# A change to a kernel

A Trainium2 kernel in raw Bass. Each change is traced through the code before it is run; then its result is given, and at the end why.

## The inputs

From the reference program:

~~~python
kernel_name = 'mk_xattn_ffn_d2_seqx_r4_d69b72'
~~~

The reference program's inputs, by name, type and shape:

~~~text
x: float32 [2, 512, 1024]
ctx_4096: float32 [2, 1024, 1024]
mask_SxS2_bk0: bool [512, 1024]
L0_xattn_w_q: float32 [1024, 1024]
L0_xattn_w_k: float32 [256, 1024]
L0_xattn_w_v: float32 [256, 1024]
L0_xattn_w_out: float32 [1024, 1024]
L0_ffn_W_base: float32 [1024, 1024]
L0_ffn_b_base: float32 [1024]
L0_ffn_enc0: float32 [32, 1024]
L0_ffn_enc1: float32 [8, 1024]
L0_ffn_coefs0: float32 [3, 1024, 32]
L0_ffn_coefs1: float32 [3, 1024, 8]
L0_ffn_mask0: bool [3, 1024, 32]
L0_ffn_mask1: bool [3, 1024, 8]
L1_xattn_x1_scale: float32 [1]
L1_xattn_x1_zp: float32 [1]
L1_xattn_x2_scale: float32 [1]
L1_xattn_x2_zp: float32 [1]
L1_ffn_W_res: float32 [16, 1024]
L1_ffn_W_pre: float32 [4, 1024]
L1_ffn_W_post: float32 [4, 1024]
L1_ffn_H_res_base: float32 [4, 4]
L1_ffn_H_pre_base: float32 [4]
L1_ffn_H_post_base: float32 [4]
L1_ffn_gate: float32 [1]
L1_ffn_W_branch: float32 [256, 256]
~~~

## The kernel

This version passes the check below. Parts that the changes do not touch are left out, as marked.

~~~python
from contextlib import ExitStack
import numpy as np
import concourse.bass as bass
import concourse.mybir as mybir
F32 = mybir.dt.float32
F32R = mybir.dt.float32r
BF16 = mybir.dt.bfloat16
U8 = mybir.dt.uint8
ALU = mybir.AluOpType
ACT = mybir.ActivationFunctionType
AX = mybir.AxisListType
ds = bass.ds
P = 128
B, S, D = 2, 512, 1024
# ... lines 15 to 18 left out
HEADS, GROUPS, DH = 32, 8, 32
HPG = HEADS // GROUPS
BG = B * GROUPS
KVT = GROUPS * DH // P
QT = S // P
NK = S2 // P
# ... lines 25 to 42 left out
def stage_a(nc, x, ctx_in, ctxT, w_q, w_k, w_v, quant, QHd, QLd, KHd, KLd, Vd, Q2d):
    with ExitStack() as stack:
        def sb(name, shape, dt=F32):
            return stack.enter_context(nc.sbuf_tensor(name, shape, dt))
        def sem(name):
            return stack.enter_context(nc.semaphore(name))
# ... lines 49 to 56 left out
        vst = XS[:, 5:7, :].rearrange("p a n -> p (a n)").rearrange("p (g k d) -> p g k d", g=GROUPS, k=NK)
# ... lines 58 to 70 left out
        psT = stack.enter_context(nc.psum_tensor("a_psT", [P, 2, KT, P], F32))
# ... lines 72 to 86 left out
        turned = sem("a_turned")
# ... lines 88 to 109 left out
        for w in range(KT, NW):
# ... lines 111 to 114 left out
            if kv_rows(w)[0] == 0:
                for c in (2 * (w - KT) + NK, 2 * (w - KT) + NK + 1):
# ... lines 117 to 127 left out
        def _(sp):
# ... lines 129 to 132 left out
            sp.wait_ge(turned, NT)
# ... lines 134 to 170 left out
            for t in (KT - 2, KT - 1):
                load_kv(t + 2)
                load_ctx(t + 2)
                store_q2(t % 2, t, slice(t * P, (t + 1) * P))
                store_queries(t)
            for what, i, n in order:
                if what == "w" and i + 1 < NW:
                    load_kv(i + 1)
                elif what == "c":
                    if i + 2 < 2 * NK:
                        load_ctx(i + 2)
                    store_q2(i % 2, i, slice(i * P, (i + 1) * P))
                elif what == "mm" and kv_rows(i)[1] is w_k:
                    b, _, r = kv_rows(i)
                    rows = slice(b * GROUPS * DH + r * P, b * GROUPS * DH + (r + 1) * P)
                    cols = slice(n * HALF, (n + 1) * HALF)
                    store(2 * i + n + 1 + 4, n, KHd[rows, cols], KLd[rows, cols])
                elif what == "v" and kv_rows(i)[2] == KVT - 1:
# ... lines 189 to 192 left out
            for u in range(2):
                sp.wait_ge(stored[u], 32 + 32 * (KT + B * KVT))
                sp.wait_ge(q2_stored[u], 16 + 16 * NK)
# ... lines 196 to 202 left out
        def _(pe):
            def turn(src, n_minus_one, slot):
                if n_minus_one is not None:
                    pe.wait_ge(split, n_minus_one)
                for k in range(KT):
                    last = pe.transpose(psT[:, slot, k, :], src[:, k * P:(k + 1) * P], ident[:])
                last.then_inc(turned, 1)
            def product(w_slot, mh, ml, n, slot):
                cols = slice(n * HALF, (n + 1) * HALF)
# ... lines 212 to 224 left out
            for what, i, n in order:
                if what == "mm":
                    ctx_tiles = NK if kv_rows(i)[0] == 0 else 2 * NK
# ... lines 228 to 232 left out
                elif what == "v":
# ... lines 234 to 236 left out
        def _(act):
# ... lines 238 to 242 left out
            for t in range(NT + LAG):
# ... lines 244 to 246 left out
                if t >= LAG:
                    c = t - LAG
                    hi_part(XTh[:, :, c * P:(c + 1) * P], psT[:, c % 2, :, :], turned, c + 1)
# ... lines 250 to 262 left out
            for what, i, n in order:
# ... lines 264 to 266 left out
                elif what == "c":
                    hi_part(XTh[:, :, (i - NK) * P:(i - NK + 1) * P], tile_view(ctst, i % 2), ct_in[i % 2],
                            16 * (i // 2 + 1))
                elif what == "mm" and kv_rows(i)[1] is w_k:
# ... lines 271 to 274 left out
        def _(dve):
# ... lines 276 to 283 left out
            for t in range(NT + LAG):
# ... lines 285 to 290 left out
                if 1 <= t <= NT:
                    c = slice(t - 1, t)
# ... lines 293 to 297 left out
                if t >= LAG:
                    c = slice((t - LAG) * P, (t - LAG + 1) * P)
                    lo_part(XTl[:, :, c], XTh[:, :, c].bitcast(F32), psT[:, (t - LAG) % 2, :, :], t - LAG + 1)
# ... lines 301 to 305 left out
                dve.wait_ge(q_scaled, c + 1)
                dve.tensor_scalar(qy[:, u, :], qy[:, u, :], QMAX, QMIN, ALU.min, ALU.max).then_inc(q_step, 1)
                dve.wait_ge(q_step, c * 2 + 4)
                dve.wait_ge(q2_stored[u], stores)
                dve.tensor_scalar(q2[:, u, :], qy[:, u, :], ROUND, -(ROUND + QMID), ALU.add, ALU.add
                                  ).then_inc(q_step, 1)
            def store_lo(hi_count, slot, ps_slot, scale):
                dve.wait_ge(mm_hi, hi_count)
                dve.scalar_tensor_tensor(out=ol[:, slot, :], in0=psM[:, ps_slot, :], scalar=scale,
                                         in1=oh[:, slot, :].bitcast(F32), op0=ALU.mult,
                                         op1=ALU.subtract).then_inc(mm_free, 1)
            with dve.Fori(0, KT // 2) as j:
                for u in range(2):
                    t = j * 2 + u
                    lo_part(WTl[:, 1 - u, :, :], WTh[:, 1 - u, :, :].bitcast(F32), tile_view(wst, 1 - u),
                            t * 2 + (NT + 2))
                    store_lo(t * 2 + 1, 0, 2 * u, inv_root)
                    lo_part(CTl[:, :, ds(t * P, P)], CTh[:, :, ds(t * P, P)].bitcast(F32), tile_view(ctst, u),
                            t * 2 + (NT + 3))
                    quantise(t, u, j * 16 + 16)
                    store_lo(t * 2 + 2, 1, 2 * u + 1, inv_root)
            hi_tiles, k_halves = NT + 1 + 2 * KT, 2 * KT
            values = 0
            for what, i, n in order:
                if what == "w":
                    hi_tiles += 1
                    lo_part(WTl[:, i % 2, :, :], WTh[:, i % 2, :, :].bitcast(F32), tile_view(wst, i % 2), hi_tiles)
                elif what == "c":
                    hi_tiles += 1
                    c = slice((i - NK) * P, (i - NK + 1) * P)
                    lo_part(XTl[:, :, c], XTh[:, :, c].bitcast(F32), tile_view(ctst, i % 2), hi_tiles)
                    quantise(i, i % 2, 16 * (i // 2 + 1))
                elif what == "mm" and kv_rows(i)[1] is w_k:
                    k_halves += 1
                    store_lo(k_halves, n, (2 * i + n) % 4, 1.0)
                elif what == "mm":
                    m = 2 * i + n
                    dve.wait_ge(mm_done, m + 1)
                    dve.tensor_copy(vT[:, n * HALF:(n + 1) * HALF], psM[:, m % 4, :]).then_inc(mm_free, 1)
                else:
                    b, _, r = kv_rows(i)
                    values += 1
                    dve.wait_ge(turned, NT + values)
                    if b == 1:
                        dve.wait_ge(v_stored, 16)
                    gs = slice(r * HPG, (r + 1) * HPG)
                    dve.tensor_copy(vst[:, gs, :, :].rearrange("p g k d -> p k g d"),
                                    psT[:, n % 2, :, :].rearrange("p k (g d) -> p k g d", g=HPG)
                                    ).then_inc(split, 1)
        @block.gpsimd
        def _(pool):
            identity(pool, ident, setup)
            pool.memset(eps[:], LN_EPS).then_inc(setup, 1)
            pool.dma_start(qs[:, 0:1], quant[2].partition_broadcast(P)).then_inc(par, 16)
            pool.dma_start(qs[:, 1:2], quant[3].partition_broadcast(P)).then_inc(par, 16)
            for t in range(NT):
                pool.wait_ge(scales_ready, t + 1)
                if t >= 2:
                    pool.wait_ge(turned, t - 1)
                pool.tensor_scalar(xn[:, t % 2, :], XS[:, t, :], rstd[:, t:t + 1], nmr[:, t:t + 1],
                                   ALU.mult, ALU.add).then_inc(xn_ready, 1)
            pool.wait_ge(par_ready, 1)
            def scale(c, u, c_loads):
                pool.wait_ge(c_in[u], c_loads)
                pool.wait_ge(q_step, c * 2 + 1)
                pool.sem_inc(waited, 1)
                pool.tensor_scalar(qy[:, u, :], cst[:, u, :], qinv[:, 0:1], qs[:, 1:2], ALU.mult, ALU.add
                                   ).then_inc(q_scaled, 1)
            with pool.Fori(0, NK) as j:
                for u in range(2):
                    scale(j * 2 + u, u, j * 16 + 16)
def stage_b(nc, mask, QHd, QLd, KHd, KLd, Vd, AOd, start_early_loads=None):
    with ExitStack() as stack:
        def sb(name, shape, dt=F32):
            return stack.enter_context(nc.sbuf_tensor(name, shape, dt))
        def sem(name):
            return stack.enter_context(nc.semaphore(name))
        STEPS = QT * HPG
        BODY = 2 * STEPS
        UNIT = 2 * HPG
# ... lines 386 to 392 stand in the diff
        Qs = sb("b_Qs", [P, 2, HPG, S], F32R)
        Ks = sb("b_Ks", [P, 2, S2], F32R)
        Vs = sb("b_Vs", [P, 2, NK, DH])
        Sc = sb("b_Sc", [P, 4, S2])
        Pr = sb("b_Pr", [P, PR, S2])
        PT = sb("b_PT", [P, 2, NK, HPG, UQ])
        mins = sb("b_mins", [P, 4])
        sums = sb("b_sums", [P, 2, STEPS])
        rec = sb("b_rec", [P, 2, STEPS])
        Os = sb("b_Os", [P, S])
        AOs = sb("b_AOs", [P, 2, S])
        psS = stack.enter_context(nc.psum_tensor("b_psS", [P, 2, S2], F32))
        psT = stack.enter_context(nc.psum_tensor("b_psT", [P, NK, P], F32))
        psO = stack.enter_context(nc.psum_tensor("b_psO", [P, 2, S], F32))
        setup = sem("b_setup")
        mask_in = sem("b_mask_in")
        mbias_ready = sem("b_mbias")
        waited = sem("b_waited")
        qkv_in = [sem(f"b_qkv{u}") for u in range(2)]
        first_in = sem("b_first")
        scored = sem("b_scored")
        masked = sem("b_masked")
        probs = sem("b_probs")
        turned = [sem(f"b_turned{f}") for f in range(2)]
        kept = [sem(f"b_kept{f}") for f in range(2)]
        weighed = sem("b_weighed")
        rec_ready = sem("b_rec")
        spread = sem("b_spread")
        O_kept = sem("b_Okept")
        AO_ready = sem("b_AO")
        stored = [sem(f"b_stored{u}") for u in range(2)]
        block = stack.enter_context(nc.Block())
        QKV_DMAS = 9
        def queries(k):
            return slice(k // HPG % 2 * P, (k // HPG % 2 + 1) * P)
        @block.sync
        def _(sp):
            def load_scores(bg, u):
                for s4, src in enumerate((QHd, QLd, QHd, QLd)):
                    sp.dma_start(Qs[s4 * DH:(s4 + 1) * DH, u, :, :].bitcast(F32),
                                 src[ds(bg, 1)].rearrange("a (h d) q -> d (a h) q", h=HPG)).then_inc(qkv_in[u], 16)
                for s4, src in enumerate((KHd, KHd, KLd, KLd)):
                    sp.dma_start(Ks[s4 * DH:(s4 + 1) * DH, u, :].bitcast(F32),
                                 src[ds(bg * DH, DH), :]).then_inc(qkv_in[u], 16)
            def load_values(bg, u):
                sp.dma_start(Vs[:, u, :, :].rearrange("p k d -> p (k d)"),
                             Vd[ds(bg, 1)].rearrange("a p n -> p (a n)")).then_inc(qkv_in[u], 16)
            def store(bg, u):
                sp.wait_ge(AO_ready, bg + 1)
                sp.dma_start(AOd[ds(bg, 1)].rearrange("a p q -> p (a q)"), AOs[:, u, :]).then_inc(stored[u], 16)
            for s4, src in enumerate((KHd, KHd, KLd, KLd)):
                sp.dma_start(Ks[s4 * DH:(s4 + 1) * DH, 0, :].bitcast(F32), src[0:DH, :]).then_inc(first_in, 16)
            for heads, done in ((slice(0, 1), first_in), (slice(1, HPG), qkv_in[0])):
                for s4, src in enumerate((QHd, QLd, QHd, QLd)):
                    sp.dma_start(Qs[s4 * DH:(s4 + 1) * DH, 0, heads, :].bitcast(F32),
                                 src[0].rearrange("(h d) q -> d h q", h=HPG)[:, heads, :]).then_inc(done, 16)
            load_values(0, 0)
            load_scores(1, 1)
            load_values(1, 1)
            if start_early_loads:
                start_early_loads(sp)
            with sp.Fori(0, BG // 2 - 1) as it:
                for u in range(2):
                    sp.wait_ge(scored, it * BODY + (u + 1) * STEPS)
                    load_scores(it * 2 + (u + 2), u)
                    sp.wait_ge(weighed, (it * 2 + (u + 1)) * (STEPS // UNIT))
                    load_values(it * 2 + (u + 2), u)
                    store(it * 2 + u, u)
            for u in range(2):
                store(BG - 2 + u, u)
            sp.wait_ge(stored[0], 16 * (BG // 2))
            sp.wait_ge(stored[1], 16 * (BG // 2) + 16)
        @block.tensor
        def _(pe):
            def score(it, k, very_first=False):
                u, j = divmod(k, STEPS)
                qt, h = divmod(j, HPG)
                if j == 0 and not very_first:
                    pe.wait_ge(qkv_in[u], (it + 1) * (16 * QKV_DMAS))
                for n in range(2):
                    last = pe.matmul(psS[:, k % 2, n * HALF:(n + 1) * HALF], Qs[:, u, h, qt * P:(qt + 1) * P],
                                     Ks[:, u, n * HALF:(n + 1) * HALF], start=True, stop=True)
                last.then_inc(scored, 1)
            def weigh(it, k, first=False):
                u, unit, kt = (k // UNIT - 1) // 2 % 2, k // UNIT - 1, k % UNIT
                if kt == 0:
                    pe.wait_ge(kept[0], it * BODY + k)
                    pe.wait_ge(kept[1], it * BODY + k)
                    if unit % 2 == 0 and not first:
                        pe.wait_ge(AO_ready, it * 2 + (u - 1))
                cols = slice(unit % 2 * UQ, (unit % 2 + 1) * UQ)
                for h in range(HPG):
                    last = pe.matmul(psO[h * DH:(h + 1) * DH, u, cols], Vs[:, u, kt, :], PT[:, unit % 2, kt, h, :],
                                     start=(kt == 0), stop=(kt == NK - 1))
                if kt == NK - 1:
                    last.then_inc(weighed, 1)
            def spread_rec(bg, u):
                pe.wait_ge(rec_ready, bg + 1)
                pe.wait_ge(O_kept, bg + 1)
                for qt in range(QT):
                    for h in range(HPG):
                        one = rec[:, u, qt * HPG + h:qt * HPG + h + 1].to_broadcast([P, DH])
                        last = pe.matmul(psO[h * DH:(h + 1) * DH, u, qt * P:(qt + 1) * P], one, ident[:],
                                         start=True, stop=True)
                last.then_inc(spread, 1)
            def body(it, first=False, last=False):
                for k in range(BODY):
                    u, j = divmod(k, STEPS)
                    if not (last and k + 2 >= BODY):
                        pe.wait_ge(masked, it * BODY + (k + 1))
                        if k + 2 < BODY:
                            score(it, k + 2)
                        else:
                            score(it + 1, k + 2 - BODY)
                    pe.wait_ge(probs, it * BODY + (k + 1))
                    for f in range(2):
                        if f == 1 and not (first and k < UNIT):
                            weigh(it, k, first)
                        if not (first and k == 0):
                            pe.wait_ge(kept[f], it * BODY + k)
                        for kt in range(NK)[PARTS[f]]:
                            last_t = pe.transpose(psT[:, kt, :], Pr[:, k % PR, kt * P:(kt + 1) * P], ident[:])
                        last_t.then_inc(turned[f], 1)
                        if f == 0 and j == UNIT + 3 and not (first and u == 0):
                            spread_rec(it * 2 + (u - 1), 1 - u)
            pe.wait_ge(setup, 2)
            pe.wait_ge(first_in, 16 * 8)
            score(0, 0, very_first=True)
            pe.wait_ge(qkv_in[0], 16 * QKV_DMAS)
            score(0, 1)
            body(0, first=True)
            with pe.Fori(1, BG // 2 - 1) as it:
                body(it)
            body(BG // 2 - 1, last=True)
            for k in range(UNIT):
                weigh(BG // 2, k)
            spread_rec(BG - 1, 1)
        @block.scalar
        def _(act):
            def exponentials(it, k, first=False):
                act.wait_ge(masked, it * BODY + (k + 1))
                if not (first and k < PR):
                    act.wait_ge(turned[1], it * BODY + (k + 1 - PR))
                u, j = divmod(k, STEPS)
                if j == 0 and not first:
                    act.wait_ge(rec_ready, it * 2 + (u - 1))
                act.activation(Pr[:, k % PR, :], Sc[:, k % 4, :], ACT.Exp, bias=mins[:, k % 4:k % 4 + 1], scale=-1.0,
                               accum_out=sums[:, u, j:j + 1]).then_inc(probs, 1)
            def keep(it, k, first=False):
                act.wait_ge(turned[0], it * BODY + (k + 1))
                if not (first and k < 2 * UNIT):
                    if k % UNIT == 0:
                        act.wait_ge(weighed, it * (BODY // UNIT) + (k // UNIT - 1))
                act.copy(PT[:, (k // UNIT) % 2, PARTS[0], k % HPG, queries(k)], psT[:, PARTS[0], :]).then_inc(kept[0], 1)
            def keep_O(bg, u, first=False):
                act.wait_ge(weighed, (bg + 1) * (STEPS // UNIT))
                if not first:
                    act.wait_ge(AO_ready, bg)
                act.copy(Os[:], psO[:, u, :]).then_inc(O_kept, 1)
            def body(it, first=False, last=False):
                for k in range(BODY):
                    u, j = divmod(k, STEPS)
                    if k + 1 < BODY:
                        exponentials(it, k + 1, first)
                    elif not last:
                        exponentials(it + 1, 0)
                    keep(it, k, first)
                    if not (first and u == 0):
                        if j == UNIT:
                            keep_O(it * 2 + (u - 1), 1 - u, first and u == 1)
            act.dma_start(mk8[:], mask.rearrange("(t p) k -> p t k", p=P)).then_inc(mask_in, 16)
            exponentials(0, 0, True)
            body(0, first=True)
            with act.Fori(1, BG // 2 - 1) as it:
                body(it)
            body(BG // 2 - 1, last=True)
            keep_O(BG - 1, 1)
        @block.vector
        def _(dve):
            def mask_min(it, k, first=False):
                dve.wait_ge(scored, it * BODY + (k + 1))
                if not (first and k < 4):
                    dve.wait_ge(probs, it * BODY + (k - 3))
                qt = (k % STEPS) // HPG
                dve.sem_inc(waited, 1)
                dve.tensor_tensor_reduce(out=Sc[:, k % 4, :], in0=psS[:, k % 2, :], in1=mbias[:, qt, :], scale=1.0,
                                         scalar=3.4e38, op0=ALU.add, op1=ALU.min,
                                         accum_out=mins[:, k % 4:k % 4 + 1]).then_inc(masked, 1)
            def keep(it, k, first=False):
                dve.wait_ge(turned[1], it * BODY + (k + 1))
                if not (first and k < 2 * UNIT):
                    if k % UNIT == 0:
                        dve.wait_ge(weighed, it * (BODY // UNIT) + (k // UNIT - 1))
                dve.tensor_copy(PT[:, (k // UNIT) % 2, PARTS[1], k % HPG, queries(k)], psT[:, PARTS[1], :]
                                ).then_inc(kept[1], 1)
            def reciprocals(bg, u):
                dve.wait_ge(probs, (bg + 1) * STEPS)
                dve.reciprocal(rec[:, u, :], sums[:, u, :]).then_inc(rec_ready, 1)
            def normalise(bg, u, stores):
                dve.wait_ge(spread, bg + 1)
                dve.wait_ge(O_kept, bg + 1)
                if stores is not None:
                    dve.wait_ge(stored[u], stores)
                dve.tensor_tensor(AOs[:, u, :], psO[:, u, :], Os[:], ALU.mult).then_inc(AO_ready, 1)
            def body(it, first=False, last=False):
                for k in range(BODY):
                    u, j = divmod(k, STEPS)
                    if k + 2 < BODY:
                        mask_min(it, k + 2, first)
                    elif not last:
                        mask_min(it + 1, k + 2 - BODY)
                    keep(it, k, first)
                    if not (first and u == 0):
                        if j == 0:
                            reciprocals(it * 2 + (u - 1), 1 - u)
                        if j == UNIT + 5:
                            normalise(it * 2 + (u - 1), 1 - u, None if first else it * 16)
            dve.sem_inc(stored[1], 16)
            dve.sem_inc(qkv_in[0], 16 * 4)
            dve.wait_ge(mask_in, 16)
            for qt in range(QT):
                dve.tensor_scalar(mbias[:, qt, :], mk8[:, qt, :], -MASKED, MASKED, ALU.mult,
                                  ALU.add).then_inc(mbias_ready, 1)
            dve.wait_ge(mbias_ready, QT)
            mask_min(0, 0, True)
            mask_min(0, 1, True)
            body(0, first=True)
            with dve.Fori(1, BG // 2 - 1) as it:
                body(it)
            body(BG // 2 - 1, last=True)
            reciprocals(BG - 1, 1)
            normalise(BG - 1, 1, 16 * (BG // 2))
        @block.gpsimd
        def _(pool):
            identity(pool, ident, setup)
class EarlyLoads:
    def __init__(self, nc, stack, XR):
        self.XR = XR
        self.src = stack.enter_context(nc.sbuf_tensor("c_src", [P, 2, D], F32))
        self.wst = stack.enter_context(nc.sbuf_tensor("c_wst", [P, 2, D], F32))
        self.wf = stack.enter_context(nc.sbuf_tensor("c_wf", [P, KT, P], F32))
        self.low_in = stack.enter_context(nc.semaphore("c_low_in"))
        self.w_in = [stack.enter_context(nc.semaphore(f"c_w{u}")) for u in range(2)]
        part = self.src[:, 0, :]
        self.c0 = part[:, 0:EXP * KT * R0].rearrange("p (e n) -> p e n", e=EXP)
        self.c1 = part[:, EXP * KT * R0:EXP * KT * RANK].rearrange("p (e n) -> p e n", e=EXP)
        m_bytes = self.wf[:, 0:2, :].bitcast(U8).rearrange("p a n -> p (a n)")
        self.m0 = m_bytes[:, 0:EXP * KT * R0].rearrange("p (e n) -> p e n", e=EXP)
        self.m1 = m_bytes[:, EXP * KT * R0:EXP * KT * RANK].rearrange("p (e n) -> p e n", e=EXP)
        self.DMAS = 4 * EXP + 2 + 1
    def start(self, sp, w_out, enc0, enc1, coefs0, coefs1, mask0, mask1, fourier):
        done = self.low_in
        for e in range(EXP):
            sp.dma_start(self.c0[:, e, :], coefs0[e].rearrange("(p t) r -> p (t r)", t=KT)).then_inc(done, 16)
            sp.dma_start(self.c1[:, e, :], coefs1[e].rearrange("(p t) r -> p (t r)", t=KT)).then_inc(done, 16)
            sp.dma_start(self.m0[:, e, :], mask0[e].rearrange("(p t) r -> p (t r)", t=KT)).then_inc(done, 16)
            sp.dma_start(self.m1[:, e, :], mask1[e].rearrange("(p t) r -> p (t r)", t=KT)).then_inc(done, 16)
        sp.dma_start(self.src[0:R0, 1, :], enc0).then_inc(done, 16)
        sp.dma_start(self.src[R0:RANK, 1, :], enc1).then_inc(done, 16)
        for u in range(2):
            sp.dma_start(self.wst[:, u, :], w_out[u * P:(u + 1) * P, :]).then_inc(self.w_in[u], 16)
        sp.dma_start(self.XR[:], fourier.rearrange("(p t) n -> p t n", t=KT)).then_inc(done, 16)
class QuantLoads:
    def __init__(self, nc, stack):
        self.WOh = stack.enter_context(nc.sbuf_tensor("WOh", [P, KT, D], F32R))
        self.q2 = self.WOh[:].bitcast(BF16).rearrange("p k (a n) -> p (k a) n", a=2)
        self.par = stack.enter_context(nc.sbuf_tensor("d_par", [P, 4], F32))
        self.par_in = stack.enter_context(nc.semaphore("d_par_in"))
        self.q2_in = [stack.enter_context(nc.semaphore(f"d_q2in{b}")) for b in range(B)]
    def start(self, sp, quant, Q2d):
        for i in range(4):
            sp.dma_start(self.par[:, i:i + 1], quant[i].partition_broadcast(P)).then_inc(self.par_in, 16)
        for b in range(B):
            rows = Q2d[b * S2:(b + 1) * S2, :].rearrange("(k p) n -> p k n", p=P)
            sp.dma_start(self.q2[:, b * NK:(b + 1) * NK, :], rows).then_inc(self.q2_in[b], 16)
def stage_c(nc, XR, rstd, nmr, early, late, x, w_out, W_base, b_base, AOd, quant, Q2d):
    with ExitStack() as stack:
        def sb(name, shape, dt=F32):
            return stack.enter_context(nc.sbuf_tensor(name, shape, dt))
        def sem(name):
            return stack.enter_context(nc.semaphore(name))
# ... lines 674 to 687 left out
        psT = stack.enter_context(nc.psum_tensor("c_psT", [P, 1, KT, P], F32))
# ... lines 689 to 729 left out
        def _(sp):
# ... lines 731 to 748 left out
            for r, (t_rows, e_rows) in enumerate(((hi_rows, hi_rows), (lo_rows, hi_rows), (hi_rows, lo_rows))):
                rows = slice(r * RANK, (r + 1) * RANK)
# ... lines 751 to 764 left out
        def _(pe):
            def turn(dst_slot, rows, done):
                for k in range(KT):
                    last = pe.transpose(psT[:, dst_slot, k, :], rows[:, k * P:(k + 1) * P], ident[:])
                last.then_inc(done, 1)
            def layer(n, u, w_hi, w_lo, count):
# ... lines 771 to 773 left out
                cols = slice(n * HALF, (n + 1) * HALF)
# ... lines 775 to 783 left out
            for n in range(2):
                cols = slice(n * HALF, (n + 1) * HALF)
# ... lines 786 to 792 left out
            def update(t, u):
                pe.wait_ge(Et_ready, t + 1)
                for n in range(2):
                    cols = slice(n * (KT // 2), (n + 1) * (KT // 2))
                    mm = pe.matmul(psT[:, 0, cols, :].rearrange("p k n -> p (k n)"), Et[:, u, :],
# ... lines 798 to 829 left out
        def _(act):
# ... lines 831 to 845 left out
            def norm_hi(u, count, mm_count):
                act.wait_ge(xn_turned, count)
                act.wait_ge(mm_done, mm_count)
                act.activation(Lh[:, u, :, :], psT[:, 0, :, :], ACT.Copy).then_inc(op_hi, 1)
# ... lines 850 to 885 left out
        def _(dve):
# ... lines 887 to 907 left out
            def norm_lo(u, count):
                lo_part(Ll[:, u, :, :], psT[:, 0, :, :], Lh[:, u, :, :], op_hi, count, op_split)
# ... lines 910 to 929 left out
            def add_update(t, u, loads):
                dve.wait_ge(lowrank, t + 1)
                dve.wait_ge(w_in[u], loads)
                dve.tensor_tensor(wst[:, u, :].rearrange("p (k n) -> p k n", k=KT), psT[:, 0, :, :],
# ... lines 934 to 978 left out
def stage_d(nc, XR, rstd, nmr, late):
    with ExitStack() as stack:
        def sb(name, shape, dt=F32):
            return stack.enter_context(nc.sbuf_tensor(name, shape, dt))
        def sem(name):
            return stack.enter_context(nc.semaphore(name))
# ... lines 985 to 1015 left out
        turned = sem("d_turned")
        kept = sem("d_kept")
# ... lines 1018 to 1026 left out
        def tiles(engine, body, new_batch=None):
# ... lines 1028 to 1038 left out
        def _(pe):
            pe.wait_ge(setup, 4)
            pe.wait_ge(identb_ready, 1)
            def turn(u):
                for k in range(KT):
                    last = pe.transpose(psB[:, u, k, :], q1[:, u, k * P:(k + 1) * P], identb[:])
                last.then_inc(turned, 1)
            def column_sums(b):
# ... lines 1047 to 1049 left out
                for n in range(2):
                    for k in range(NK):
                        last = pe.matmul(psM[:, 0, n * HALF:(n + 1) * HALF], onesb[:],
                                         q2[:, b * NK + k, n * HALF:(n + 1) * HALF],
                                         start=(k == 0), stop=(k == NK - 1))
# ... lines 1055 to 1059 left out
            def body(t, u, b, left):
                if left > 1:
                    pe.wait_ge(offset, t + 2)
                    pe.wait_ge(kept, t + 1)
                    turn(1 - u)
                pe.wait_ge(kept, t + 2)
                pe.wait_ge(resid, t + 1)
                for n in range(2):
                    for k in range(KT):
                        mm = pe.matmul(psM[:, u, n * HALF:(n + 1) * HALF], q1T[:, u, k, :],
                                       q2[:, b * NK + k, n * HALF:(n + 1) * HALF],
# ... lines 1071 to 1074 left out
        def _(act):
# ... lines 1076 to 1083 left out
            def keep(t, u):
                act.wait_ge(turned, t + 1)
                act.wait_ge(mm_done, t + 1)
                act.copy(q1T[:, u, :, :], psB[:, u, :, :]).then_inc(kept, 1)
            def take_off(t, u):
                act.wait_ge(clipped, t + 1)
                if not (isinstance(t, int) and t < 2):
                    act.wait_ge(turned, t - 1)
# ... lines 1092 to 1112 left out
        def _(dve):
            dve.sem_inc(kept, 1)
# ... lines 1115 to 1177 left out
def stage_e(nc, XR, rstd, nmr, W_res, W_pre, W_post, H_res_base, H_pre_base, H_post_base, gate, W_branch, out):
    with ExitStack() as stack:
        def sb(name, shape, dt=F32):
            return stack.enter_context(nc.sbuf_tensor(name, shape, dt))
        def sem(name):
            return stack.enter_context(nc.semaphore(name))
# ... lines 1184 to 1186 left out
        assert 1 + PER_LOOP * sum(LOOPS) == SINK_ITERS
# ... lines 1188 to 1231 left out
        psT = stack.enter_context(nc.psum_tensor("e_psT", [P, 2, KT, P], F32))
        psL = stack.enter_context(nc.psum_tensor("e_psL", [P, HALF], F32))
        psG0 = stack.enter_context(nc.psum_tensor("e_psG", [P, BT, P], F32))
        psG = (psG0[:], psT[:, 0, 0:BT, :])
# ... lines 1236 to 1245 left out
        turned = sem("e_turned")
        kept = sem("e_kept")
# ... lines 1248 to 1269 left out
        def psX(u):
            return psT[:, u, 0:2 * CH // P, :].rearrange("p k n -> p (k n)")
# ... lines 1272 to 1286 left out
        def _(pe):
            pe.wait_ge(setup, 2)
            pe.wait_ge(w_in, 48)
            for k in range(KT):
                last = pe.transpose(psT[:, 1, k, 0:NL], wn[:, k * P:(k + 1) * P], ident[0:NL, 0:NL])
            last.then_inc(turned, 1)
            def turn(t):
                pe.wait_ge(normed, t + 1)
                if t >= 1:
                    pe.wait_ge(kept, t + 1)
                for k in range(KT):
                    last = pe.transpose(psT[:, t % 2, k, :], XN[:, t, k * P:(k + 1) * P], ident[:])
                last.then_inc(turned, 1)
            def logits(b):
                pe.wait_ge(kept, 2 + (b + 1) * BT)
# ... lines 1302 to 1349 left out
        def _(act):
# ... lines 1351 to 1377 left out
            def post(t, u):
                act.wait_ge(pre_turned, t + 3)
                act.wait_ge(branch, t + 1)
                act.copy(xpT[:, u, :, :], psP[:, u, :, :]).then_inc(pre_kept, 1)
# ... lines 1382 to 1412 left out
        def _(dve):
# ... lines 1414 to 1422 left out
            dve.memset(wT[:, :, NL:PAD], 0.0).then_inc(kept, 1)
            dve.wait_ge(turned, 1)
            dve.tensor_copy(wT[:, :, 0:NL], psT[:, 1, :, 0:NL]).then_inc(kept, 1)
            def keep(t):
                dve.wait_ge(turned, t + 2)
                dve.tensor_copy(xT[:, :, t * P:(t + 1) * P], psT[:, t % 2, :, :]).then_inc(kept, 1)
# ... lines 1429 to 1505 left out
            groups = [(c, slice(cuts[c], cuts[c + 1])) for c in range(CHAINS)]
# ... lines 1507 to 1610 left out
def program(nc, x, ctx_in, ctxT, mask, w_q, w_k, w_v, w_out, W_base, b_base, enc0, enc1, coefs0, coefs1, mask0, mask1,
# ... lines 1612 to 1616 left out
    Vd = scratch("Vd", [BG, P, NK * DH], F32)
# ... lines 1618 to 1659 left out
~~~

## The check

Each version is built for the chip and then run in the instruction-level simulator with its race detector on. The run must end, and the outputs must be finite and agree with the reference within bounds. A version can fail by a data race, a semaphore race, a deadlock, NaN or inf, wrong values, a read of memory that it has not written, or a refusal by the build. The simulator fills memory that was never written with NaN and refuses most reads of bytes that still belong to an earlier tile. The race detector takes semaphore waits and drains, with what follows from them, as order. Queue order serves between TensorE's matmuls and transposes, except in the row-tile case below; on another engine it does not order a compute instruction's write after an earlier compute instruction's read, whatever the distance. It also counts as data races, when nothing orders them, two engines on one PSUM bank and 32-partition quadrant, reads included; two matmuls from different row tiles of one tiling mode into one bank and quadrant; and two Pool instructions in which different Q7 cores both read or both write the same 16 partitions, the cores being counted from each operand's start partition. A wait on an engine's compute instruction covers its earlier compute instructions. Most reads of SBUF or PSUM bytes last written under another tensor's name are refused, padding included.

## Change 1, to the kernel above

~~~diff
--- before.py
+++ after.py
@@ -386,7 +386,7 @@
         UQ = 2 * P
         assert UNIT == NK
         PR = 4
-        PARTS = (slice(0, NK // 2), slice(NK // 2, NK))
+        PARTS = (slice(0, 5), slice(5, NK))
         ident = sb("b_ident", [P, P])
         mk8 = sb("b_mk8", [P, QT, S2], U8)
         mbias = sb("b_mbias", [P, QT, S2], BF16)
~~~

### Trace

1. The diff has one hunk in `stage_b`. `PARTS` goes from `(slice(0, NK // 2), slice(NK // 2, NK))` to `(slice(0, 5), slice(5, NK))`. It is used in the tensor queue's `for kt in range(NK)[PARTS[f]]`, in ScalarE's `keep` (`PARTS[0]`) and in VectorE's `keep` (`PARTS[1]`). The buffers touched are `psT` and `PT`; the semaphores around them are `turned[0..1]`, `kept[0..1]` and `weighed`.

2. Sizes first. `HPG = HEADS // GROUPS` = 4, so `UNIT = 2 * HPG` = 8, and `assert UNIT == NK` makes NK 8. The old split was 0..3 and 4..7; the new one is 0..4 and 5..7. Both cover all eight blocks once, so no block of `PT` goes unwritten or is written twice.

3. Shapes: the ScalarE copy writes `PT[:, slot, 0:5, h, queries]`, which is [128, 5, 128], from `psT[:, 0:5, :]`, also [128, 5, 128]. The VectorE copy is [128, 3, 128] on both sides. Both engines may read PSUM and write SBUF, and the operands are fp32. These are legal.

4. Semaphore counts: `last_t.then_inc(turned[f], 1)` still fires once per part and per k, since each part is non-empty. `kept[0]` and `kept[1]` still rise by one per k. Does any wait then miss its count? No constant depends on part length, so no deadlock arises here.

5. Banks: `psT` is `[P, NK, P]` F32, which is 8 × 128 × 4 = 4096 bytes per partition, two banks of 2048. Before it comes `psS`, 2 × 1024 × 4 = 8192 bytes, four whole banks; `psO`, 2 × 512 × 4 = 4096 bytes, takes the last two. So `psT` starts on a bank edge. Each kt is 512 bytes: kt 0..3 lie in its first bank and kt 4..7 in its second. The old split fell on that edge. The new part 0 takes kt 4 from the second bank, which part 1 (kt 5..7) also uses.

6. First trip, it = 0, k = 0, tensor queue. After `probs` reaches 1, f = 0 skips the `kept` wait (`first and k == 0`), transposes kt 0..4, and the last raises `turned[0]` to 1. For f = 1, `weigh` is skipped since `first and k < UNIT`, and the `kept[1]` wait is skipped too. Transposes of kt 5..7 into the second bank follow at once.

7. Meanwhile ScalarE's `keep(0, 0)` does `act.wait_ge(turned[0], 1)` and copies `psT[:, 0:5, :]`, reading kt 4 in the second bank on all four quadrants. Is anything placed between that read and the writes of kt 5..7? The read needs only `turned[0]` ≥ 1; the writes wait for no `kept[0]` value. Neither side is ordered after the other. The bytes are disjoint, but the Trainium skill's PSUM page says a collision is judged by bank and quadrant, disjoint columns included.

8. Middle trip, k = 3. The f = 0 transposes wait `kept[0]` ≥ 3 and then write kt 4, in the second bank. VectorE's `keep` for k = 2 reads kt 5..7 after `turned[1]` ≥ 3 and raises `kept[1]` to 3 when done. The tensor queue waits for `kept[1]` ≥ 3 only at f = 1, after kt 4 has been written. A second unordered pair stands there. Does `probs` ≥ 4 close it? ScalarE's exponential for k = 3 needs `masked` 4, which VectorE issued before its `keep` of k = 2 (`mask_min(it, k + 2)` at k = 1), so it does not cover that copy.

9. A third pair: ScalarE's read of kt 4 and VectorE's read of kt 5..7 for the same k. VectorE waits `turned[1]`, ScalarE `turned[0]`; neither waits for the other's `kept`. Reads against reads in one bank and quadrant count too.

10. `weigh` at kt == 0 waits for both `kept[0]` and `kept[1]`, so the consumer of `PT` still sees both parts whole, and that place stays sound. Within the tensor queue, `weigh` sits between the two parts but for k ≥ 8 with k % 8 ≠ 0 it holds no `kept` wait, so the pair of step 7 recurs later as well.

11. Ranking: values, counts and shapes hold, so wrong values or a hang are not expected first. The PSUM bank conflict of step 7 is present from the first trip, with no wait able to separate the accesses. The forecast is a data race reported on the second bank of `b_psT`, between ScalarE's copy and TensorE's transposes.

Verdict before the run: it fails with a data race (chance of passing: 3 in 100).

### Result

The version failed with a data race.

~~~text
PsumBankConflict: PSUM bank conflict (core 0): Activation READ(b_psT) and the earlier PE WRITE(b_psT) both use PSUM bank 5, partitions 0-31, and nothing orders them: the earlier instruction is PE instruction #878 and engine Activation is only synchronized with PE instructions through #875.
Prior Instruction I-1655 :  PE Matmult out=[dt.float32@b_psT_set+896:[[1024, 128], [1, 128]]] in=[dt.float32@b_ident_set:[[128, 128], [1, 128]], dt.float32@b_Pr_set+896:[[4096, 128], [1, 128]]] start_tensor_calc=True stop_tensor_calc=True is_transpose=True tile_size=(128, 128) tile_position=(0, 0)  update:S[b_turned1]++1
Current Instruction I-3600 : ACT TensorCopy wait:S[b_turned0]>=1 out=[dt.float32@b_PT_set:[[16384, 128], [1024, 5], [1, 128]]] in=[dt.float32@b_psT_set:[[1024, 128], [1, 640]]]  update:S[b_kept0]++1
~~~

## Trying a fix

Step 7 found this fault. PE #878 is the `kt` 7 transpose (offset 896) into bank 5; `turned[0]` covers PE only through #875, `kt` 4, which ScalarE's 640-element copy reads. Steps 8 and 9 name the two other pairs, so all three need ordering.

~~~diff
--- before.py
+++ after.py
@@ -509,6 +509,9 @@
                         if f == 1 and not (first and k < UNIT):
                             weigh(it, k, first)
-                        if not (first and k == 0):
-                            pe.wait_ge(kept[f], it * BODY + k)
+                        if f == 1:
+                            pe.wait_ge(kept[0], it * BODY + (k + 1))
+                        elif not (first and k == 0):
+                            pe.wait_ge(kept[0], it * BODY + k)
+                            pe.wait_ge(kept[1], it * BODY + k)
                         for kt in range(NK)[PARTS[f]]:
                             last_t = pe.transpose(psT[:, kt, :], Pr[:, k % PR, kt * P:(kt + 1) * P], ident[:])
~~~

The second bank now passes in turn from the `kt` 4 write to ScalarE's copy, the `kt` 5..7 writes, VectorE's copy and the next `kt` 4 write, which orders all three pairs. The 5/3 split stays. The new risk is a wait cycle, yet both copies need only scores, masks, probabilities and `weighed` counts issued before the new waits, and the counts match at trip edges. A conflict in another buffer hidden by the first remains possible but unlikely. Chance of passing: 94 in 100.

The patched version passed the check.

The run reports neither the pair nor a deadlock; at `k` = 0 the only added wait is the one on `kept[0]` before `kt` 5..7, and it closes the reported pair; the patched version was not run on a chip. Neither wait was tested alone. The patch cures the fault and keeps the 5/3 split, but gives up the overlap of the two copies. The `kept[1]` wait need only precede `kt` 4, not `kt` 0..3. The forecast's "need only scores, masks, probabilities and `weighed` counts" is false: the copies also wait for `turned[f]`, and in their queues they stand behind waits for `rec_ready`, `AO_ready`, `spread`, `O_kept` and `stored`.

## Why change 1 failed

The rule that decides the case, given by the check and by the Trainium skill's PSUM page, is order by bank and 32-partition quadrant, not by address. Before the change each part had its own bank, so `turned[f]` before the copy and `kept[f]` before the next write ordered its only two engines. A chip would be harmed if the accesses overlap: the page reports `PSUM_COLLISION` and wrong data in the colliding read.

The trace in hindsight. The forecast was right. Steps 5 to 7 decided it and hold. The pair recurs at `k % 8 == 0` as well, since the wait on `kept[0]` in `weigh` covers only the copy for k - 1 there. The pairs of steps 8 and 9 follow from the printed waits but were not reported, so no run confirms them singly. The patched version orders all three pairs while part 0 still reaches into the second bank.

To carry over. When a change moves the cut at which two engines share a PSUM tensor, convert the cut to bytes and check that it falls on a 2 KiB bank edge; if not, look for waits that order, directly or through a third engine, every two engines' accesses to the same quadrant of the shared bank.
